# A change to a kernel

A Trainium2 kernel in Tile. Each change is traced through the code before it is run; then its result is given, and at the end why.

## The inputs

The reference program's inputs, by name, type and shape:

~~~text
x: float32 [32, 8, 256, 256]
L0_conv_K_local: float32 [8, 1, 3, 3]
L0_conv_Wp: float32 [128, 8, 3, 3]
L0_conv_bp: float32 [128]
L0_conv_Wu: float32 [8, 128, 1, 1]
L0_conv_bu: float32 [8]
L0_conv_Wg1: float32 [8, 24, 3, 3]
L0_conv_bg1: float32 [8]
L0_conv_Wg2: float32 [8, 8, 1, 1]
L0_conv_bg2: float32 [8]
L1_conv_weight: float32 [8, 8, 3, 3]
L1_conv_bias: float32 [8]
L2_conv_weight: float32 [8, 8, 3, 3]
L2_conv_bias: float32 [8]
L3_conv_weight: float32 [1, 1, 5, 5]
~~~

## The kernel

This version passes the check below.

~~~python
from contextlib import ExitStack
import numpy as np
import concourse.bass as bass
import concourse.tile as tile
from concourse import mybir
from concourse._compat import with_exitstack
F32 = mybir.dt.float32
BF16 = mybir.dt.bfloat16
AF = mybir.ActivationFunctionType
ALU = mybir.AluOpType
AX = mybir.AxisListType
PSUM = bass.MemoryType.PSUM
DRAM = bass.MemoryType.DRAM
P = 128
C = 8
H = W = 256
HB = 16
RB = H // HB
HP, WP = H + 2, W + 2
NPX = RB * W
NCH = NPX // 512
PW = 8
TY, TX = H // RB, W // PW
SY = TY + 1
SN = (TX + 2) * SY + 1
AT = SY + 1
RN = TX * SY - 1
RINGS = (
    (0, 16, PW - 1, PW, -SY, 1, 0),
    (16, 16, 0, PW, SY, 1, 0),
    (32, 8, (RB - 1) * PW, 1, -1 - SY, 3, SY),
    (56, 8, 0, 1, 1 - SY, 3, SY),
)
RING = 80
STEPS = 15
R_, EPS_, BETA_ = 3.9, 0.3, 0.15
FLOOR = -1.0e12
ROUND = 12582912.0
MAX_Q = 127.0
def window(ap, offset, dims):
    return bass.AP(ap.tensor, ap.offset + offset, [list(d) for d in dims])
@with_exitstack
def kernel_body(
    ctx, tc, x, patch, ring, wp, bp, wu, bu, wg1, wga, wgb, bg1, wg2, bg2, w1, b1, w2, b2, w3,
    w3h, eye, gavg, gavr, gsel, out,
):
    nc = tc.nc
    B = x.shape[0]
    keep = ctx.enter_context(tc.tile_pool(name="keep", bufs=1))
    dram = ctx.enter_context(tc.tile_pool(name="dram", bufs=1, space=DRAM))
    small = ctx.enter_context(tc.tile_pool(name="small", bufs=4))
    def const(pool, src, shape, name):
        t = pool.tile(shape, F32, name=name)
        nc.sync.dma_start(t, src)
        return t
    gavg_sb = const(keep, gavg, [P, P], "gavg_sb")
    gavr_sb = const(keep, gavr, [P, P], "gavr_sb")
    gsel_sb = const(keep, gsel, [P, 4], "gsel_sb")
    eye_sb = const(keep, eye, [P, P], "eye_sb")
    ones = keep.tile([P, P], F32, name="ones")
    nc.vector.memset(ones, 1.0)
    stat1 = keep.tile([P, B, 2], F32, name="stat1")
    peak1 = keep.tile([P, B], F32, name="peak1")
    x1_d = [dram.tile([P, NPX], F32, name=f"x1_d{b}") for b in range(B)]
    x3_d = [dram.tile([P, NPX], F32, name=f"x3_d{b}") for b in range(2)]
    def group_stats(psum, bn, dst, avg):
        mv = small.tile([P, 2], F32, name="mv")
        nc.vector.bn_aggr(mv, bn.rearrange("p a b -> p (a b)"))
        ps = psum.tile([P, 512], F32, name="ps")
        nc.tensor.matmul(ps[:, 0:1], avg, mv[:, 0:1], start=True, stop=True)
        nc.vector.tensor_copy(dst[:, 0:1], ps[:, 0:1])
        t = small.tile([P, 4], F32, name="t")
        nc.vector.tensor_tensor(t[:, 0:1], mv[:, 0:1], dst[:, 0:1], ALU.subtract)
        nc.vector.tensor_tensor(t[:, 1:2], t[:, 0:1], t[:, 0:1], ALU.mult)
        nc.vector.tensor_tensor(t[:, 1:2], t[:, 1:2], mv[:, 1:2], ALU.add)
        ps2 = psum.tile([P, 512], F32, name="ps2", tag="ps")
        nc.tensor.matmul(ps2[:, 0:1], avg, t[:, 1:2], start=True, stop=True)
        u = small.tile([P, 4], F32, name="u")
        nc.vector.tensor_scalar(u[:, 0:1], ps2[:, 0:1], 1e-5, None, ALU.add)
        nc.scalar.activation(u[:, 1:2], u[:, 0:1], AF.Sqrt)
        nc.vector.reciprocal(u[:, 2:3], u[:, 1:2])
        nc.vector.tensor_tensor(u[:, 2:3], u[:, 2:3], u[:, 0:1], ALU.mult)
        nc.vector.tensor_tensor(u[:, 3:4], u[:, 2:3], u[:, 1:2], ALU.add)
        nc.vector.tensor_scalar(u[:, 3:4], u[:, 3:4], 0.5, None, ALU.mult)
        nc.vector.reciprocal(dst[:, 1:2], u[:, 3:4])
    def by_group(psum, st):
        sel = small.tile([P, 4, 2], F32, name="sel")
        for j in range(2):
            nc.vector.tensor_scalar(sel[:, :, j], gsel_sb, st[:, j : j + 1], None, ALU.mult)
        ps = psum.tile([P, 512], F32, name="ps")
        nc.tensor.matmul(ps[:, 0:8], ones, sel.rearrange("p a b -> p (a b)"), start=True, stop=True)
        got = small.tile([P, 4, 2], F32, name="got")
        nc.vector.tensor_copy(got.rearrange("p a b -> p (a b)"), ps[:, 0:8])
        return got
    def beside(queue, t, src, q):
        row, long = HB * WP, (HB - 1) * WP - 2
        for i, (p, to, at) in enumerate(((P - C, 1, 0), (0, 0, 1))):
            queue.dma_start(
                t[q + 24 * i : q + 24 * i + 24, :, :].rearrange("p k w -> p (k w)")[
                    :, to * WP : to * WP + long
                ],
                window(src, p * row + at * WP, [[row, C], [1, 3], [1, long]]),
            )
    def top(psum, t, name):
        m = small.tile([P, 1], F32, name=f"m_{name}")
        nc.vector.tensor_reduce(m, t, AX.X, ALU.max, apply_absolute_value=True)
        ps = psum.tile([P, 512], F32, name="ps")
        nc.tensor.matmul(ps[0:1, 0:P], m, eye_sb, start=True, stop=True)
        g = small.tile([1, 1], F32, name=f"g_{name}")
        nc.vector.tensor_reduce(g, ps[0:1, 0:P], AX.X, ALU.max)
        ps2 = psum.tile([P, 512], F32, name="ps2", tag="ps")
        nc.tensor.matmul(ps2[:, 0:1], ones[0:1, :], g, start=True, stop=True)
        got = keep.tile([P, 1], F32, name=f"top_{name}")
        nc.vector.tensor_copy(got, ps2[:, 0:1])
        return got
    with ExitStack() as es:
        wt = es.enter_context(tc.tile_pool(name="wt0", bufs=1))
        dp = es.enter_context(tc.tile_pool(name="drive", bufs=1))
        imp = es.enter_context(tc.tile_pool(name="im", bufs=2))
        qp = es.enter_context(tc.tile_pool(name="quarters", bufs=2))
        hp = es.enter_context(tc.tile_pool(name="h", bufs=3))
        ps_c = es.enter_context(tc.tile_pool(name="ps_c", bufs=3, space=PSUM))
        ps_n = es.enter_context(tc.tile_pool(name="ps_n", bufs=2, space=PSUM))
        psum = es.enter_context(tc.tile_pool(name="ps_a", bufs=3, space=PSUM))
        patch_sb = const(wt, patch, [P, C, P], "patch_sb")
        ring_sb = const(wt, ring, [RING, C, P], "ring_sb")
        wp_sb = const(wt, wp, [72, P], "wp_sb")
        bp_sb = const(wt, bp, [P, 1], "bp_sb")
        wu_sb = const(wt, wu, [P, 4, 32], "wu_sb")
        bu_sb = const(wt, bu, [P, 1], "bu_sb")
        wg1_sb = const(wt, wg1, [P, 3, 3, P], "wg1_sb")
        wga_sb = const(wt, wga, [96, P], "wga_sb")
        wgb_sb = const(wt, wgb, [72, P], "wgb_sb")
        bg1_sb = const(wt, bg1, [P, 1], "bg1_sb")
        wg2_sb = const(wt, wg2, [P, P], "wg2_sb")
        bg2_sb = const(wt, bg2, [P, 1], "bg2_sb")
        for t in (patch_sb, ring_sb):
            flat = t.rearrange("p c m -> p (c m)")
            nc.vector.tensor_scalar(flat, flat, -R_ * (1.0 - BETA_) * EPS_, None, ALU.mult)
        for c in range(C):
            nc.vector.scalar_tensor_tensor(
                patch_sb[:, c, :], eye_sb, -R_ * (1.0 - BETA_) * (1.0 - EPS_), patch_sb[:, c, :],
                ALU.mult, ALU.add,
            )
        xb = wt.tile([P, RB, WP], F32, name="xb")
        nh = wt.tile([P, HB + 2, WP], F32, name="nh")
        zero = wt.tile([C, WP], F32, name="zero")
        hbs = [wt.tile([72, 2, WP], F32, name=f"hb{i}") for i in range(2)]
        states = [wt.tile([P, 4, SN], F32, name=f"state{i}") for i in range(2)]
        rings = [wt.tile([RING, 4, SN], F32, name=f"rings{i}") for i in range(2)]
        for t in (xb, nh, zero, *hbs, *states, *rings):
            nc.gpsimd.memset(t, 0.0)
        xn_d = [dram.tile([C, HP, WP], F32, name=f"xn_d{i}") for i in range(3)]
        xr_d = [dram.tile([P, HB, W], F32, name=f"xr_d{i}") for i in range(3)]
        nr_d = [dram.tile([P, HB, WP], F32, name=f"nr_d{i}") for i in range(3)]
        cr_d = [dram.tile([P, HB, WP], F32, name=f"cr_d{i}") for i in range(3)]
        for t in xn_d:
            nc.sync.dma_start(
                window(t, 0, [[HP * WP, C], [(HP - 1) * WP, 2], [1, WP]]),
                nh[0:C, 0:2, :],
            )
        def inner(c):
            return states[c // 4][:, c % 4, AT : AT + TX * SY].rearrange("p (x y) -> p x y", y=SY)[:, :, 0:TY]
        def spread(half):
            long = 3 * SN + RN
            state = states[half]
            row = state.ap[0][0]
            to = rings[half].rearrange("p c n -> p (c n)")
            for q, n, p, step, far, m, by in RINGS:
                at = p * row + AT + far
                dims = [[step * row, n]] + ([[by, m]] if m > 1 else []) + [[1, long]]
                nc.sync.dma_start(to[q : q + n * m, 0:long], window(state, at, dims))
        def on_rows(t, width):
            return window(t, 0, [[width, P], [C * HB * width, RB], [1, width]])
        def lattice(b):
            xi = xb[:, :, 1 : 1 + W]
            nc.sync.dma_start(xi, x[b].rearrange("c (k r) w -> (c k) r w", k=HB))
            nc.sync.dma_start(
                on_rows(xr_d[b % 3], W), x[b].rearrange("c (k r) w -> (c k) r w", k=HB)
            )
            yield 6
            bn = small.tile([P, RB, 6], F32, name="bn0")
            for r in range(RB):
                nc.vector.bn_stats(bn[:, r, :], xb[:, r, 1 : 1 + W])
            st = small.tile([P, 2], F32, name="st")
            group_stats(psum, bn, st, gavg_sb)
            yield 2
            flat = dp.tile([P, NPX], F32, name="dr")
            nc.vector.tensor_scalar(
                flat.rearrange("p (x r w) -> p r x w", x=TX, r=RB),
                xi.rearrange("p r (x w) -> p r x w", w=PW),
                st[:, 0:1], st[:, 1:2], ALU.subtract, ALU.mult,
            )
            nc.vector.tensor_scalar(xi, xi, st[:, 0:1], st[:, 1:2], ALU.subtract, ALU.mult)
            nc.sync.dma_start(
                window(xn_d[b % 3], WP, [[HP * WP, C], [RB * WP, HB], [1, RB * WP]]),
                xb.rearrange("p r w -> p (r w)"),
            )
            nc.sync.dma_start(on_rows(nr_d[b % 3], WP), xb)
            yield 3
            for t4 in range(TX // 4):
                ps = psum.tile([P, 512], F32, name="ps")
                for j in range(4):
                    nc.tensor.transpose(
                        ps[:, bass.ts(j, P)], flat[:, bass.ts(4 * t4 + j, P)], eye_sb
                    )
                nc.scalar.copy(flat[:, bass.ts(t4, 512)], ps)
                if t4 % 4 == 3:
                    yield 0.5
            dr = flat.rearrange("p (x c y) -> p c x y", x=TX, c=C)
            for c in range(C):
                v = inner(c)
                nc.vector.scalar_tensor_tensor(
                    v, dr[:, c], 1.0, dr[:, c], ALU.subtract, ALU.mult
                )
                if c % 4 == 3:
                    spread(c // 4)
            nc.scalar.mul(flat, flat, BETA_)
            yield 1.5
            for step in range(STEPS):
                for half in range(2):
                    for c in range(4 * half, 4 * half + 4):
                        ps = ps_c.tile([P, 512], F32, name="psc")
                        o = ps.rearrange("p (x y) -> p x y", y=TY)
                        v = inner(c)
                        nc.tensor.matmul(o, patch_sb[:, c, :], v, start=True, stop=False)
                        nc.tensor.matmul(
                            o, ring_sb[:, c, :],
                            rings[half][:, c % 4, 0 : TX * SY].rearrange(
                                "p (x y) -> p x y", y=SY
                            )[:, :, 0:TY],
                            start=False, stop=True,
                        )
                        nc.vector.scalar_tensor_tensor(v, o, FLOOR, dr[:, c], ALU.max, ALU.add)
                        if step < STEPS - 1:
                            nc.vector.scalar_tensor_tensor(v, v, 1.0, v, ALU.subtract, ALU.mult)
                        else:
                            nc.vector.tensor_scalar(
                                dr[:, c], v, 0.0001, 1.0 - 0.0001, ALU.max, ALU.min
                            )
                    if step < STEPS - 1:
                        spread(half)
                    yield 1
            for t4 in range(TX // 4):
                ps = psum.tile([P, 512], F32, name="ps")
                for j in range(4):
                    nc.tensor.transpose(
                        ps[:, bass.ts(j, P)], flat[:, bass.ts(4 * t4 + j, P)], eye_sb
                    )
                nc.vector.tensor_copy(
                    xb[:, :, 1 + 32 * t4 : 33 + 32 * t4].rearrange("p r (x w) -> p r x w", w=PW),
                    ps.rearrange("p (x r w) -> p r x w", x=4, r=RB),
                )
                if t4 % 4 == 3:
                    yield 0.5
            nc.sync.dma_start(on_rows(cr_d[b % 3], WP), xb)
        LATTICE = 11 + 1 + 1.5 + 2 * STEPS + 1
        def beside_blocks(t, src, q, k0, n, pad):
            row = (HB + 2 * pad) * WP
            for i, (p, k) in enumerate(((P - C, k0 - 1), (0, k0 + 1))):
                to = t[q + 24 * i : q + 24 * i + 24, :, :].rearrange("p k w -> p (k w)")
                a, z = max(k, -pad), min(k + n, HB + pad)
                for at, m, source, row_, start in (
                    (a - k, z - a, src, row, p * row + (a + pad) * WP),
                    (0, a - k, zero, WP, 0),
                    (z - k, k + n - z, zero, WP, 0),
                ):
                    if m > 0:
                        long = m * WP - 2
                        nc.scalar.dma_start(
                            to[:, at * WP : at * WP + long],
                            window(source, start, [[row_, C], [1, 3], [1, long]]),
                        )
        def gated(b):
            xn, xr, nr, cr = xn_d[b % 3], xr_d[b % 3], nr_d[b % 3], cr_d[b % 3]
            bn = small.tile([P, NCH, 6], F32, name="bn")
            ext = small.tile([P, 2, NCH], F32, name="ext")
            run = 8 * WP - 2
            def hidden(r2):
                pn = ps_n.tile([P, 512], F32, name="pn")
                late = []
                def second():
                    for hh, r in late:
                        q, i = divmod(r, 4)
                        nc.tensor.matmul(
                            pn[32 * q : 32 * q + 32, :], wu_sb[:, i, :], hh,
                            start=i == 0, stop=i == 3,
                        )
                    late.clear()
                for half in range(2):
                    im = imp.tile([72, 2, 8 * WP], F32, name="im")
                    for dy in range(3):
                        for k in range(2):
                            at = ((2 * r2 + k) * RB + 8 * half + dy) * WP
                            nc.gpsimd.dma_start(
                                im[24 * dy : 24 * dy + 24, k, 0:run],
                                window(xn, at, [[HP * WP, C], [1, 3], [1, run]]),
                            )
                    for rows in ((0, 4, 1, 5), (2, 6, 3, 7)):
                        four = []
                        for i, j in enumerate(rows):
                            ph = psum.tile([P, 512], F32, name="ph", tag="ps")
                            nc.tensor.matmul(
                                ph.rearrange("p (k w) -> p k w", w=W), wp_sb,
                                im[:, :, j * WP : j * WP + W], start=True, stop=True,
                            )
                            hh = hp.tile([P, 512], F32, name="hh", bufs=6)
                            nc.scalar.activation(hh, ph, AF.Relu, bias=bp_sb)
                            four.append((hh, 8 * half + j))
                            if i == 1:
                                second()
                            yield
                        late += four
                second()
                nc.scalar.activation(
                    nh[:, 1 + 2 * r2 : 3 + 2 * r2, 1 : 1 + W],
                    pn.rearrange("p (k w) -> p k w", w=W), AF.Sigmoid, bias=bu_sb,
                )
                if r2 > 0:
                    beside_blocks(hbs[(r2 - 1) % 2], nh, 0, 2 * r2 - 2, 2, 1)
                if r2 == NCH - 1:
                    beside_blocks(hbs[r2 % 2], nh, 0, 2 * r2, 2, 1)
            quarter = {}
            def gate(r2):
                k0 = 2 * r2
                if r2 % 2 == 0:
                    for name, t in (("xq", nr), ("cq", cr)):
                        quarter[name] = qp.tile([P, 4, WP], F32, name=name)
                        nc.scalar.dma_start(quarter[name], t[:, k0 : k0 + 4, :])
                    quarter["ha"] = qp.tile([96, 4, WP], F32, name="ha")
                    for q, t in ((0, nr), (48, cr)):
                        beside_blocks(quarter["ha"], t, q, k0, 4, 0)
                xc = hp.tile([P, 2, W], F32, name="xc", bufs=2)
                nc.scalar.dma_start(xc, xr[:, k0 : k0 + 2, :])
                xq, cq, ha = (
                    quarter[n][:, 2 * (r2 % 2) : 2 * (r2 % 2) + 2, :] for n in ("xq", "cq", "ha")
                )
                pg = ps_n.tile([P, 512], F32, name="pg", tag="pn")
                o = pg.rearrange("p (k w) -> p k w", w=W)
                for s, src in enumerate((xq, cq, nh[:, k0 + 1 : k0 + 3, :])):
                    for dx in range(3):
                        nc.tensor.matmul(
                            o, wg1_sb[:, s, dx, :], src[:, :, dx : dx + W],
                            start=s == dx == 0, stop=False,
                        )
                    yield
                nc.tensor.matmul(o, wga_sb, ha[:, :, 0:W], start=False, stop=False)
                nc.tensor.matmul(o, wgb_sb, hbs[r2 % 2][:, :, 0:W], start=False, stop=True)
                g1 = hp.tile([P, 512], F32, name="g1", tag="gt", bufs=2)
                nc.scalar.activation(g1, pg, AF.Relu, bias=bg1_sb)
                yield
                pq = psum.tile([P, 512], F32, name="pq", tag="ps")
                nc.tensor.matmul(pq, wg2_sb, g1, start=True, stop=True)
                gt = hp.tile([P, 2, W], F32, name="gt", tag="gt", bufs=2)
                nc.scalar.activation(gt.rearrange("p r w -> p (r w)"), pq, AF.Sigmoid, bias=bg2_sb)
                ci = cq[:, :, 1 : 1 + W]
                ni = nh[:, k0 + 1 : k0 + 3, 1 : 1 + W]
                df = hp.tile([P, 2, W], F32, name="df", bufs=1)
                nc.vector.tensor_tensor(df, ci, ni, ALU.subtract)
                nc.vector.tensor_tensor(gt, gt, df, ALU.mult)
                nc.vector.tensor_tensor(gt, gt, ni, ALU.add)
                nc.vector.tensor_tensor(xc, xc, gt, ALU.add)
                flat = xc.rearrange("p k w -> p (k w)")
                nc.vector.bn_stats(bn[:, r2, :], flat)
                nc.vector.tensor_reduce(ext[:, 0, r2 : r2 + 1], flat, AX.X, ALU.max)
                nc.vector.tensor_reduce(ext[:, 1, r2 : r2 + 1], flat, AX.X, ALU.min)
                nc.gpsimd.dma_start(x1_d[b][:, bass.ts(r2, 512)], flat)
                yield
            gates = (None for r2 in range(NCH) for _ in gate(r2))
            for r2 in range(NCH):
                for i, _ in enumerate(hidden(r2)):
                    yield
                    if r2 > 1 and i % 3 == 2:
                        next(gates)
                        yield
            for _ in gates:
                yield
            st = stat1[:, b, :]
            group_stats(psum, bn, st, gavr_sb)
            ext2 = small.tile([P, 2], F32, name="ext2")
            nc.vector.tensor_reduce(ext2[:, 0:1], ext[:, 0, :], AX.X, ALU.max)
            nc.vector.tensor_reduce(ext2[:, 1:2], ext[:, 1, :], AX.X, ALU.min)
            nc.vector.tensor_scalar(ext2, ext2, st[:, 0:1], st[:, 1:2], ALU.subtract, ALU.mult)
            nc.vector.tensor_reduce(peak1[:, b : b + 1], ext2, AX.X, ALU.max, apply_absolute_value=True)
        GATED = NCH * (RB + 5)
        done = 0
        rest = (None for b in range(B) for _ in gated(b))
        for b in range(B):
            at = 0
            for load in lattice(b):
                at += load
                due = ((b - 1.25) * LATTICE + at) * GATED / LATTICE
                while done < due:
                    next(rest)
                    done += 1
        for _ in rest:
            pass
    with ExitStack() as es:
        wt = es.enter_context(tc.tile_pool(name="wt1", bufs=1))
        two = es.enter_context(tc.tile_pool(name="two", bufs=2))
        psum = es.enter_context(tc.tile_pool(name="ps_b", bufs=3, space=PSUM))
        ps_v = es.enter_context(tc.tile_pool(name="ps_v", bufs=5, space=PSUM))
        w1_sb = const(wt, w1, [P, 4, P], "w1_sb")
        b1_sb = const(wt, b1, [P, 1], "b1_sb")
        w2_sb = const(wt, w2, [P, 4, P], "w2_sb")
        b2_sb = const(wt, b2, [P, 1], "b2_sb")
        w3_sb = const(wt, w3, [P, 5, P], "w3_sb")
        w3h_sb = const(wt, w3h, [72, 2, P], "w3h_sb")
        w1f = w1_sb.rearrange("p a b -> p (a b)")
        sc = wt.tile([P, 4], F32, name="sc")
        for j, m in ((0, top(psum, peak1, "x")), (1, top(psum, w1f, "w"))):
            nc.vector.reciprocal(sc[:, j : j + 1], m)
            nc.vector.tensor_scalar(sc[:, j : j + 1], sc[:, j : j + 1], MAX_Q, None, ALU.mult)
        nc.vector.tensor_tensor(sc[:, 2:3], sc[:, 0:1], sc[:, 1:2], ALU.mult)
        nc.vector.reciprocal(sc[:, 3:4], sc[:, 2:3])
        def quantize(dst, t, s):
            nc.vector.tensor_scalar(t, t, s, MAX_Q, ALU.mult, ALU.min)
            nc.vector.tensor_scalar(t, t, -MAX_Q, ROUND, ALU.max, ALU.add)
            nc.scalar.activation(dst, t, AF.Copy, bias=-ROUND)
        w1_bf = wt.tile([P, 4, P], BF16, name="w1_bf")
        quantize(w1_bf.rearrange("p a b -> p (a b)"), w1f, sc[:, 1:2])
        qh = wt.tile([P, HB, WP], BF16, name="qh")
        qb = wt.tile([72, HB, WP], BF16, name="qb")
        xh = wt.tile([P, HB, WP], F32, name="xh")
        xb2 = wt.tile([72, HB, WP], F32, name="xb2")
        xr = wt.tile([P, 2, C, W + 4], F32, name="xr")
        xr2 = wt.tile([72, C, W + 4], F32, name="xr2")
        for t in (qh, qb, xh, xb2, xr, xr2):
            nc.gpsimd.memset(t, 0.0)
        def conv3(src, near, w, i):
            ps = ps_v.tile([P, 512], F32, name="psv")
            o = ps.rearrange("p (k w) -> p k w", w=W)
            for dx in range(3):
                nc.tensor.matmul(
                    o, w[:, dx, :], src[:, 2 * i : 2 * i + 2, dx : dx + W],
                    start=dx == 0, stop=False,
                )
            nc.tensor.matmul(
                o, w[0:72, 3, :], near[:, 2 * i : 2 * i + 2, 0:W], start=False, stop=True
            )
            return ps
        def layer1(b):
            x1 = two.tile([P, NPX], F32, name="x1")
            nc.gpsimd.dma_start(x1, x1_d[b])
            for k in range(4):
                t = two.tile([P, 1024], F32, name="tq")
                nc.vector.tensor_scalar(
                    t, x1[:, bass.ts(k, 1024)], stat1[:, b, 0:1], stat1[:, b, 1:2],
                    ALU.subtract, ALU.mult,
                )
                quantize(
                    qh[:, 4 * k : 4 * k + 4, 1 : 1 + W],
                    t.rearrange("p (r w) -> p r w", w=W), sc[:, 0:1],
                )
            beside(nc.sync, qb, qh, 0)
            x2 = two.tile([P, NPX], F32, name="x2")
            bn = small.tile([P, NCH, 6], F32, name="bn")
            for i in range(NCH):
                ps = conv3(qh, qb, w1_bf, i)
                c = x2[:, bass.ts(i, 512)]
                nc.scalar.activation(c, ps, AF.Identity, bias=b1_sb, scale=sc[:, 3:4])
                nc.vector.tensor_tensor(c, c, x1[:, bass.ts(i, 512)], ALU.add)
                nc.vector.bn_stats(bn[:, i, :], c)
            st = small.tile([P, 2], F32, name="st2")
            group_stats(psum, bn, st, gavr_sb)
            return x2, st
        def layer2(b, x2, st):
            nc.vector.tensor_scalar(
                xh[:, :, 1 : 1 + W], x2.rearrange("p (k w) -> p k w", w=W),
                st[:, 0:1], st[:, 1:2], ALU.subtract, ALU.mult,
            )
            beside(nc.sync, xb2, xh, 0)
            bn = small.tile([P, NCH, 6], F32, name="bn")
            for i in range(NCH):
                ps = conv3(xh, xb2, w2_sb, i)
                c = x2[:, bass.ts(i, 512)]
                nc.vector.scalar_tensor_tensor(c, ps, b2_sb, c, ALU.add, ALU.add)
                nc.vector.bn_stats(bn[:, i, :], c)
            x3 = x3_d[b % 2]
            nc.gpsimd.dma_start(x3, x2)
            st3 = small.tile([P, 2], F32, name="st3")
            group_stats(psum, bn, st3, gavr_sb)
            gs = by_group(psum, st3)
            y = two.tile([P, 2, C, W], F32, name="y")
            for k in range(HB):
                nc.gpsimd.dma_start(
                    y[RB * (k % 8) : RB * (k % 8) + RB, k // 8, :, :],
                    window(x3, k * W, [[C * NPX, RB], [NPX, C], [1, W]]),
                )
            return y, gs
        def layer3(b, y, gs):
            for g in range(4):
                for k in range(2):
                    nc.vector.tensor_scalar(
                        xr[:, k, 2 * g : 2 * g + 2, 2 : 2 + W], y[:, k, 2 * g : 2 * g + 2, :],
                        gs[:, g, 0:1], gs[:, g, 1:2], ALU.subtract, ALU.mult,
                    )
            wide = C * (W + 4)
            for k, p, other in ((0, 0, 1), (1, P - 2, 0)):
                nc.sync.dma_start(
                    xr2[10 * k : 10 * k + 10].rearrange("p c w -> p (c w)")[:, 0 : wide - 4],
                    window(xr, (2 * p + other) * wide, [[2 * wide, 2], [1, 5], [1, wide - 4]]),
                )
            for g in range(4):
                for k in range(2):
                    ps = ps_v.tile([P, 512], F32, name="psv")
                    o = ps.rearrange("p (c w) -> p c w", w=W)
                    for dx in range(5):
                        nc.tensor.matmul(
                            o, w3_sb[:, dx, :], xr[:, k, 2 * g : 2 * g + 2, dx : dx + W],
                            start=dx == 0, stop=False,
                        )
                    nc.tensor.matmul(
                        o, w3h_sb[:, k, :], xr2[:, 2 * g : 2 * g + 2, 0:W],
                        start=False, stop=True,
                    )
                    c = y[:, k, 2 * g : 2 * g + 2, :]
                    nc.vector.tensor_tensor(c, o, c, ALU.add)
            for k in range(2):
                nc.sync.dma_start(
                    out[b, :, k * P : (k + 1) * P, :].rearrange("c p w -> p c w"), y[:, k, :, :]
                )
        twos, threes = {}, {}
        for b in range(B + 3):
            if b >= 3:
                layer3(b - 3, *threes.pop(b - 3))
            if 1 <= b <= B:
                threes[b - 1] = layer2(b - 1, *twos.pop(b - 1))
            if b < B:
                twos[b] = layer1(b)
def laid_out(inputs):
    f = np.float32
    K = inputs["L0_conv_K_local"]
    rows = np.arange(P)
    w3 = np.zeros((P, 5, P), f)
    w3h = np.zeros((72, 2, P), f)
    k5 = inputs["L3_conv_weight"][0, 0]
    patch = np.zeros((P, C, P), f)
    ring = np.zeros((RING, C, P), f)
    for m in rows:
        for dy in range(3):
            for dx in range(3):
                y, x = m // PW + dy - 1, m % PW + dx - 1
                far = (-SY if x < 0 else SY if x >= PW else 0) + (-1 if y < 0 else y >= RB)
                p = y % RB * PW + x % PW
                if far == 0:
                    patch[p, :, m] = K[:, 0, dy, dx]
                for q, n, p0, step, far0, count, by in RINGS:
                    for j in range(count):
                        i, off = divmod(p - p0, step)
                        if far0 + j * by == far and off == 0 and 0 <= i < n:
                            ring[q + i * count + j, :, m] = K[:, 0, dy, dx]
    for dy in range(5):
        for m in rows:
            k = m + dy - 2
            if k < 0:
                w3h[10 + 5 * (k + 2) : 15 + 5 * (k + 2), 1, m] = k5[dy]
            elif k >= P:
                w3h[5 * (k - P) : 5 * (k - P) + 5, 0, m] = k5[dy]
            else:
                w3[k, :, m] = k5[dy]
    def on_rows(w):
        o, i = w.shape[:2]
        a = np.zeros((RB, i, 3, RB, o), f)
        for r in range(RB):
            for dy in range(3):
                if 0 <= r + dy - 1 < RB:
                    a[r + dy - 1, :, :, r, :] = w[:, :, dy, :].transpose(1, 2, 0)
        return a.reshape(RB * i, 3, RB * o)
    def beside(w):
        o, i = w.shape[:2]
        a = np.zeros((2, i, 3, RB, o), f)
        a[0, :, :, 0, :] = w[:, :, 0, :].transpose(1, 2, 0)
        a[1, :, :, RB - 1, :] = w[:, :, 2, :].transpose(1, 2, 0)
        return a.reshape(6 * i, RB * o)
    def whole(w):
        a = np.zeros((P, 4, P), f)
        a[:, 0:3] = on_rows(w)
        a[0 : 6 * w.shape[1], 3] = beside(w)
        return a
    def per_row(v):
        return np.tile(v, RB)[:, None]
    Wg1 = inputs["L0_conv_Wg1"]
    parts = [Wg1[:, C * s : C * s + C] for s in range(3)]
    wgb = np.zeros((72, P), f)
    wgb[0:48] = beside(parts[2])
    wu = np.zeros((P, 4, 4, C), f)
    for r in range(4):
        wu[:, r, r] = inputs["L0_conv_Wu"][:, :, 0, 0].T
    wg2 = np.zeros((RB, C, RB, C), f)
    for r in range(RB):
        wg2[r, :, r, :] = inputs["L0_conv_Wg2"][:, :, 0, 0].T
    pair = np.arange(P) % C // 2
    gavr = (pair[:, None] == pair).astype(f) / f(32)
    gavg = np.zeros((P, P), f)
    gsel = np.zeros((P, 4), f)
    for g in range(4):
        gavg[32 * g : 32 * g + 32, 32 * g : 32 * g + 32] = 1 / 32
        gsel[2 * g, g] = 1
    arrays = dict(
        x=inputs["x"],
        patch=patch,
        ring=ring,
        wp=inputs["L0_conv_Wp"].transpose(2, 1, 3, 0).reshape(72, P),
        bp=inputs["L0_conv_bp"][:, None],
        wu=wu.reshape(P, 4, 4 * C),
        bu=per_row(inputs["L0_conv_bu"]),
        wg1=np.stack([on_rows(w) for w in parts], 1),
        wga=np.concatenate([beside(w) for w in parts[:2]]),
        wgb=wgb,
        bg1=per_row(inputs["L0_conv_bg1"]),
        wg2=wg2.reshape(P, P),
        bg2=per_row(inputs["L0_conv_bg2"]),
        w1=whole(inputs["L1_conv_weight"]),
        b1=per_row(inputs["L1_conv_bias"]),
        w2=whole(inputs["L2_conv_weight"]),
        b2=per_row(inputs["L2_conv_bias"]),
        w3=w3,
        w3h=w3h,
        eye=np.eye(P, dtype=f),
        gavg=gavg,
        gavr=gavr,
        gsel=gsel,
    )
    return {k: np.ascontiguousarray(v) for k, v in arrays.items()}
def program(arrays):
    import concourse.bacc as bacc
    nc = bacc.Bacc("TRN2", target_bir_lowering=False, num_devices=1)
    args = {
        name: nc.dram_tensor(f"in_{name}", a.shape, F32, kind="ExternalInput").ap()
        for name, a in arrays.items()
    }
    out = nc.dram_tensor("out", arrays["x"].shape, F32, kind="ExternalOutput").ap()
    with tile.TileContext(nc) as tc:
        kernel_body(tc, **args, out=out)
    return nc
def kernel(**inputs):
    from concourse.bass_utils import run_bass_kernel_spmd
    arrays = laid_out({k: np.asarray(v) for k, v in inputs.items()})
    nc = program(arrays)
    r = run_bass_kernel_spmd(nc, [{f"in_{k}": a for k, a in arrays.items()}], core_ids=[0])
    return r.results[0]["out"]
~~~

## The check

Each version is built for the chip and then run in the instruction-level simulator with its race detector on. The run must end, and the outputs must be finite and agree with the reference within bounds. A version can fail by a data race, a semaphore race, a deadlock, NaN or inf, wrong values, a read of memory that it has not written, or a refusal by the build. The simulator fills memory that was never written with NaN and refuses most reads of bytes that still belong to an earlier tile. Tile gives a tile its slot at its first write; tiles of one tag take their slots in the order in which the code first writes them, while other ready work may be reordered; a deadlock over slots is found when the kernel is built.

## Change 1, to the kernel above

~~~diff
--- before.py
+++ after.py
@@ -32,6 +32,9 @@
     (56, 8, 0, 1, 1 - SY, 3, SY),
 )
 RING = 80
+CP = 6
+HALF = CP // 2
+RQ = 4
 STEPS = 15
 R_, EPS_, BETA_ = 3.9, 0.3, 0.15
 FLOOR = -1.0e12
@@ -41,7 +44,7 @@
     return bass.AP(ap.tensor, ap.offset + offset, [list(d) for d in dims])
 @with_exitstack
 def kernel_body(
-    ctx, tc, x, patch, ring, wp, bp, wu, bu, wg1, wga, wgb, bg1, wg2, bg2, w1, b1, w2, b2, w3,
+    ctx, tc, x, patch, ring, taps, pick, wp, bp, wu, bu, wg1, wga, wgb, bg1, wg2, bg2, w1, b1, w2, b2, w3,
     w3h, eye, gavg, gavr, gsel, out,
 ):
     nc = tc.nc
@@ -122,8 +125,10 @@
         ps_c = es.enter_context(tc.tile_pool(name="ps_c", bufs=3, space=PSUM))
         ps_n = es.enter_context(tc.tile_pool(name="ps_n", bufs=2, space=PSUM))
         psum = es.enter_context(tc.tile_pool(name="ps_a", bufs=3, space=PSUM))
-        patch_sb = const(wt, patch, [P, C, P], "patch_sb")
-        ring_sb = const(wt, ring, [RING, C, P], "ring_sb")
+        patch_sb = const(wt, patch, [P, CP, P], "patch_sb")
+        ring_sb = const(wt, ring, [RING, CP, P], "ring_sb")
+        taps_sb = const(wt, taps, [P, 9], "taps_sb")
+        pick_sb = const(wt, pick, [P, P], "pick_sb")
         wp_sb = const(wt, wp, [72, P], "wp_sb")
         bp_sb = const(wt, bp, [P, 1], "bp_sb")
         wu_sb = const(wt, wu, [P, 4, 32], "wu_sb")
@@ -137,7 +142,11 @@
         for t in (patch_sb, ring_sb):
             flat = t.rearrange("p c m -> p (c m)")
             nc.vector.tensor_scalar(flat, flat, -R_ * (1.0 - BETA_) * EPS_, None, ALU.mult)
-        for c in range(C):
+        nc.vector.tensor_scalar(taps_sb, taps_sb, -R_ * (1.0 - BETA_) * EPS_, None, ALU.mult)
+        nc.vector.tensor_scalar(
+            taps_sb[:, 4:5], taps_sb[:, 4:5], -R_ * (1.0 - BETA_) * (1.0 - EPS_), None, ALU.add
+        )
+        for c in range(CP):
             nc.vector.scalar_tensor_tensor(
                 patch_sb[:, c, :], eye_sb, -R_ * (1.0 - BETA_) * (1.0 - EPS_), patch_sb[:, c, :],
                 ALU.mult, ALU.add,
@@ -146,9 +155,10 @@
         nh = wt.tile([P, HB + 2, WP], F32, name="nh")
         zero = wt.tile([C, WP], F32, name="zero")
         hbs = [wt.tile([72, 2, WP], F32, name=f"hb{i}") for i in range(2)]
-        states = [wt.tile([P, 4, SN], F32, name=f"state{i}") for i in range(2)]
-        rings = [wt.tile([RING, 4, SN], F32, name=f"rings{i}") for i in range(2)]
-        for t in (xb, nh, zero, *hbs, *states, *rings):
+        states = [wt.tile([P, HALF, SN], F32, name=f"state{i}") for i in range(2)]
+        rings = [wt.tile([RING, HALF, SN], F32, name=f"rings{i}") for i in range(2)]
+        strip = wt.tile([P, RQ + 2, WP], F32, name="strip")
+        for t in (xb, nh, zero, *hbs, *states, *rings, strip):
             nc.gpsimd.memset(t, 0.0)
         xn_d = [dram.tile([C, HP, WP], F32, name=f"xn_d{i}") for i in range(3)]
         xr_d = [dram.tile([P, HB, W], F32, name=f"xr_d{i}") for i in range(3)]
@@ -160,9 +170,9 @@
                 nh[0:C, 0:2, :],
             )
         def inner(c):
-            return states[c // 4][:, c % 4, AT : AT + TX * SY].rearrange("p (x y) -> p x y", y=SY)[:, :, 0:TY]
+            return states[c // HALF][:, c % HALF, AT : AT + TX * SY].rearrange("p (x y) -> p x y", y=SY)[:, :, 0:TY]
         def spread(half):
-            long = 3 * SN + RN
+            long = (HALF - 1) * SN + RN
             state = states[half]
             row = state.ap[0][0]
             to = rings[half].rearrange("p c n -> p (c n)")
@@ -172,9 +182,25 @@
                 nc.sync.dma_start(to[q : q + n * m, 0:long], window(state, at, dims))
         def on_rows(t, width):
             return window(t, 0, [[width, P], [C * HB * width, RB], [1, width]])
+        def edges():
+            nc.sync.dma_start(strip[2:P, 0, 1 : 1 + W], strip[0 : P - 2, RQ, 1 : 1 + W])
+            nc.sync.dma_start(strip[0 : P - 2, RQ + 1, 1 : 1 + W], strip[2:P, 1, 1 : 1 + W])
         def lattice(b):
             xi = xb[:, :, 1 : 1 + W]
             nc.sync.dma_start(xi, x[b].rearrange("c (k r) w -> (c k) r w", k=HB))
+            d2 = dp.tile([P, RQ, W], F32, name="d2")
+            acc = dp.tile([P, RQ, W], F32, name="acc")
+            nc.sync.dma_start(
+                d2.rearrange("p r w -> p (r w)"),
+                window(x, (b * C + CP) * H * W, [[RQ * W, H // RQ], [H * W, 2], [1, RQ * W]]),
+            )
+            own = strip[:, 1 : 1 + RQ, 1 : 1 + W]
+            def tap(dy, dx):
+                nc.vector.scalar_tensor_tensor(
+                    acc, strip[:, dy : dy + RQ, dx : dx + W],
+                    taps_sb[:, 3 * dy + dx : 3 * dy + dx + 1],
+                    d2 if dy == 1 and dx == 0 else acc, ALU.mult, ALU.add,
+                )
             nc.sync.dma_start(
                 on_rows(xr_d[b % 3], W), x[b].rearrange("c (k r) w -> (c k) r w", k=HB)
             )
@@ -197,6 +223,14 @@
                 xb.rearrange("p r w -> p (r w)"),
             )
             nc.sync.dma_start(on_rows(nr_d[b % 3], WP), xb)
+            ps = psum.tile([P, 512], F32, name="ps")
+            nc.tensor.matmul(ps[:, 0:2], pick_sb, st, start=True, stop=True)
+            st2 = small.tile([P, 2], F32, name="st2")
+            nc.vector.tensor_copy(st2, ps[:, 0:2])
+            nc.vector.tensor_scalar(d2, d2, st2[:, 0:1], st2[:, 1:2], ALU.subtract, ALU.mult)
+            nc.vector.scalar_tensor_tensor(own, d2, 1.0, d2, ALU.subtract, ALU.mult)
+            nc.scalar.mul(d2, d2, BETA_)
+            edges()
             yield 3
             for t4 in range(TX // 4):
                 ps = psum.tile([P, 512], F32, name="ps")
@@ -208,25 +242,27 @@
                 if t4 % 4 == 3:
                     yield 0.5
             dr = flat.rearrange("p (x c y) -> p c x y", x=TX, c=C)
-            for c in range(C):
+            for c in range(CP):
                 v = inner(c)
                 nc.vector.scalar_tensor_tensor(
                     v, dr[:, c], 1.0, dr[:, c], ALU.subtract, ALU.mult
                 )
-                if c % 4 == 3:
-                    spread(c // 4)
+                if c % HALF == HALF - 1:
+                    spread(c // HALF)
             nc.scalar.mul(flat, flat, BETA_)
             yield 1.5
+            for dx in range(3):
+                tap(1, dx)
             for step in range(STEPS):
                 for half in range(2):
-                    for c in range(4 * half, 4 * half + 4):
+                    for c in range(HALF * half, HALF * half + HALF):
                         ps = ps_c.tile([P, 512], F32, name="psc")
                         o = ps.rearrange("p (x y) -> p x y", y=TY)
                         v = inner(c)
                         nc.tensor.matmul(o, patch_sb[:, c, :], v, start=True, stop=False)
                         nc.tensor.matmul(
                             o, ring_sb[:, c, :],
-                            rings[half][:, c % 4, 0 : TX * SY].rearrange(
+                            rings[half][:, c % HALF, 0 : TX * SY].rearrange(
                                 "p (x y) -> p x y", y=SY
                             )[:, :, 0:TY],
                             start=False, stop=True,
@@ -240,6 +276,21 @@
                             )
                     if step < STEPS - 1:
                         spread(half)
+                    if half == 0:
+                        for dy in (0, 2):
+                            for dx in range(3):
+                                tap(dy, dx)
+                        if step < STEPS - 1:
+                            nc.vector.tensor_scalar(acc, acc, FLOOR, None, ALU.max)
+                            nc.vector.scalar_tensor_tensor(own, acc, 1.0, acc, ALU.subtract, ALU.mult)
+                            edges()
+                        else:
+                            nc.vector.tensor_scalar(
+                                own, acc, 0.0001, 1.0 - 0.0001, ALU.max, ALU.min
+                            )
+                    elif step < STEPS - 1:
+                        for dx in range(3):
+                            tap(1, dx)
                     yield 1
             for t4 in range(TX // 4):
                 ps = psum.tile([P, 512], F32, name="ps")
@@ -248,12 +299,27 @@
                         ps[:, bass.ts(j, P)], flat[:, bass.ts(4 * t4 + j, P)], eye_sb
                     )
                 nc.vector.tensor_copy(
-                    xb[:, :, 1 + 32 * t4 : 33 + 32 * t4].rearrange("p r (x w) -> p r x w", w=PW),
-                    ps.rearrange("p (x r w) -> p r x w", x=4, r=RB),
+                    xb[0 : HB * CP, :, 1 + 32 * t4 : 33 + 32 * t4].rearrange(
+                        "p r (x w) -> p r x w", w=PW
+                    ),
+                    ps[0 : HB * CP].rearrange("p (x r w) -> p r x w", x=4, r=RB),
                 )
                 if t4 % 4 == 3:
                     yield 0.5
-            nc.sync.dma_start(on_rows(cr_d[b % 3], WP), xb)
+            nc.sync.dma_start(
+                window(cr_d[b % 3], 0, [[WP, HB * CP], [C * HB * WP, RB], [1, WP]]), xb[0 : HB * CP]
+            )
+            row = HB * WP
+            for q in range(HB // RQ):
+                for c in range(2):
+                    at = (C * RQ * q + CP + c) * row
+                    nc.sync.dma_start(
+                        window(cr_d[b % 3], at, [[WP, HB], [C * row, RQ], [1, WP]]),
+                        window(
+                            strip, (2 * q + c) * (RQ + 2) * WP + WP,
+                            [[8 * (RQ + 2) * WP, HB], [WP, RQ], [1, WP]],
+                        ),
+                    )
         LATTICE = 11 + 1 + 1.5 + 2 * STEPS + 1
         def beside_blocks(t, src, q, k0, n, pad):
             row = (HB + 2 * pad) * WP
@@ -535,8 +601,8 @@
     w3 = np.zeros((P, 5, P), f)
     w3h = np.zeros((72, 2, P), f)
     k5 = inputs["L3_conv_weight"][0, 0]
-    patch = np.zeros((P, C, P), f)
-    ring = np.zeros((RING, C, P), f)
+    patch = np.zeros((P, CP, P), f)
+    ring = np.zeros((RING, CP, P), f)
     for m in rows:
         for dy in range(3):
             for dx in range(3):
@@ -544,12 +610,12 @@
                 far = (-SY if x < 0 else SY if x >= PW else 0) + (-1 if y < 0 else y >= RB)
                 p = y % RB * PW + x % PW
                 if far == 0:
-                    patch[p, :, m] = K[:, 0, dy, dx]
+                    patch[p, :, m] = K[:CP, 0, dy, dx]
                 for q, n, p0, step, far0, count, by in RINGS:
                     for j in range(count):
                         i, off = divmod(p - p0, step)
                         if far0 + j * by == far and off == 0 and 0 <= i < n:
-                            ring[q + i * count + j, :, m] = K[:, 0, dy, dx]
+                            ring[q + i * count + j, :, m] = K[:CP, 0, dy, dx]
     for dy in range(5):
         for m in rows:
             k = m + dy - 2
@@ -601,6 +667,8 @@
         x=inputs["x"],
         patch=patch,
         ring=ring,
+        taps=np.tile(K[CP:, 0].reshape(2, 9), (P // 2, 1)),
+        pick=np.repeat((np.arange(P) == HB * CP)[:, None], P, 1).astype(f),
         wp=inputs["L0_conv_Wp"].transpose(2, 1, 3, 0).reshape(72, P),
         bp=inputs["L0_conv_bp"][:, None],
         wu=wu.reshape(P, 4, 4 * C),
~~~

### Trace

1. Hunks in order.
   - Constants: `CP = 6`, `HALF = 3`, `RQ = 4`.
   - Signature: gains `taps`, `pick`.
   - Constants in SBUF: `patch_sb` and `ring_sb` shrink to 6 channels; `taps_sb` [128,9] and `pick_sb` [128,128] are new, and the taps are scaled.
   - State: `states` and `rings` hold 3 channels each; `strip` [128,6,258] is new and zeroed.
   - `inner` and `spread`: regrouped by `HALF`. `edges()` adds two SBUF DMAs.
   - `lattice`: new `d2`, `acc` (pool `drive`, bufs=1), `tap`, one PSUM tile of tag `ps`, and `st2` in `small`.
   - Step loop: PE handles 6 channels, VectorE handles 2 by taps.
   - Output: `xb[0:96]` plus eight DMAs from `strip` to `cr_d`.
   - Host: `patch`, `ring`, `taps`, `pick`.

2. Geometry. RB=16, PW=8, TX=32, TY=16, SY=17, SN=34*17+1=579, AT=18, RN=543. In `spread`, `long` = 2*579+543 = 1701. The lowest start is AT-1-SY = 0. The highest is AT+1+SY = 36, ending at 1737 = 3*579, exactly the row of a 3-channel state. The ring matmul reads up to index 31*17+15 = 542, inside the 543 written. The last channel of each half satisfies `c % HALF == HALF - 1` at c=2 and c=5, so both spreads run before step 0. Nothing goes out of bounds.

3. Space. Removed: patch and ring 2048 B, states and rings 4*579*4 = 9264 B, so 11312. Added: pick 512, taps about 64, strip 6192, `d2` and `acc` 8192, so 14960; `st2` shares the slots of the tag `st2` that `small` already has. Growth is about 3.6 KiB. The large parts are wt about 88.2 KB, drive 24.6, im 33.0, quarters 24.8, h 22.5, keep 2.5 and small about 4: near 200 KB. The Trainium skill's SBUF page gives about 208 KiB usable, leaving over 12 KB. PSUM pools stay at 3+2+3 = 8 banks, since the new tile shares tag `ps`.

4. Loading `d2`. The source dims are [[1024,64],[65536,2],[1,1024]] from channel 6. Partition p = 2k+c therefore holds rows 4k..4k+3 of channel 6+c, and 64*2 matches the 128 destination partitions. Last trip: k=63, c=1 ends at 63*1024+65536+1024 = 131072, the end of the two channels. `taps` row p is `K[6 + p % 2]`, the same order.

5. Are the statistics right for these partitions? `st` lives on partition c*16+k, and `gavg` averages blocks of 32, so channels 6 and 7 share partitions 96 to 127. `pick` is one in row 96 for every column, so `ps[m, 0:2] = st[96, :]`. Both columns of `st` are written by `group_stats` before the matmul. The start matmul writes columns 0:2, and only those are copied to `st2`. The normalisation then matches the old path.

6. Halo. `edges()` copies row RQ of partition p-2 into row 0 of p, and row 1 of p+2 into row 5 of p. Since p±2 is the neighbouring block of the same channel, the neighbours are correct. Partitions 0 and 1 row 0, 126 and 127 row 5, and columns 0 and 257 are never written after the memset, giving the zero border. Source and destination rows differ within each DMA, so neither reads what it writes.

7. Taps. `tap(dy, dx)` reads `strip[:, dy:dy+4, dx:dx+256]`; output row i sees stored row i+dy, which is image row i+dy-1, matching the host's `m // PW + dy - 1`. Index 4 is the centre and gets the extra `-R_(1-BETA_)(1-EPS_)`. Operands are [128,4,256] fp32 in SBUF starting at partition 0, so the VectorE hang over differing quadrants does not arise, and the scalar is a [P,1] fp32.

8. Loop by hand. Before step 0, `tap(1,0)` sets `acc` from `d2` (already scaled by `BETA_` after `own` used it), then taps (1,1), (1,2). Step 0 half 0 adds the six outer taps, floors, writes `own` = (acc-1)*acc and calls `edges()`; half 1 starts the next sum from the new `own`. Step 7 repeats this. Step 14 half 0 adds the outer taps and clamps into `own`; its half 1 adds nothing. That is 15 updates, equal to the PE channels. Could a tap read an old halo, or `own` be rewritten while an edge DMA still reads it? All accesses name the tile `strip`, so Tile records the RAW and WAR edges and places semaphores that cover the DMA's completion.

9. Overflow. The floor is now applied after adding the drive, a change negligible at 1e12. `own` reaches about 1e24 and the weighted sum stays near 1e25, far below fp32 range. A large positive sum would square without a bound, but the PE path has the same upper behaviour. The sum order changes; 15 map steps amplify rounding somewhat, as the old PE order already did, leaving a small numerical risk.

10. Channels 6 and 7 in `flat`. They are still transposed and scaled, but only `ps[0:96]` goes back, into `xb[0:96]`. Partitions 96 to 127 of `xb` keep normalised input, and the output DMA reads only `xb[0:96]`. For the next image the load rewrites all interior columns.

11. Output layout. `cr_d` stores (r, c, k) at ((8r+c)*16+k)*258. The main DMA covers c below 6. For q, c the strip source begins at partition 2q+c and steps 8 partitions in dim 0, thus block 4k+q, whose rows are 16k+4q+r'. Destination `at` = (32q+6+c)*16*258 plus k*258 plus r'*8*16*258, which is r = 4q+r'. Trip q=0,c=0 reads partitions 0,8..120; q=3,c=1 reads 7..127. All 32 missing (r, c) rows are written, with zero side columns. Dim 0 alone selects SBUF partitions, as the SBUF page of the Trainium skill demands.

12. Reuse. `d2` is last read by `tap(1,0)` of step 13 and `acc` by the final clamp, so the next lattice's bufs=1 slots come free without needing a later tile. The new `ps` tile closes with the `st2` copy before any yield. `cr_d[b % 3]` gains writers in the same tile, all issued before the gated reads of image b; Tile orders them. The yields still sum to `LATTICE`.

13. Host. `K[:CP, 0, dy, dx]` has 6 values for `patch[p, :, m]` and `ring[...]`. Both new arrays are [128,9] and [128,128] and reach `kernel_body` by name.

14. Forecast: a pass. The riskiest new access is the `strip` halo exchanged by DMA between tap groups; `edges()` right after the `own` write, tracked on one tile, closes it. Residual doubt rests on rounding and on a builder rule not printed.

Verdict before the run: it passes the check (chance of passing: 88 in 100).

### Result

The version passed the check. It also gave the right result on a Trainium2 chip.

## Why change 1 passed

A near version produced NaN or inf:

~~~text
NonfiniteError: strip_180 has 118349 nonfinite elements, 90.29312133789063%
~~~

From that version to this one:

~~~diff
--- before.py
+++ after.py
@@ -282,4 +282,5 @@
                                 tap(dy, dx)
                         if step < STEPS - 1:
+                            nc.vector.tensor_scalar(acc, acc, FLOOR, None, ALU.max)
                             nc.vector.scalar_tensor_tensor(own, acc, 1.0, acc, ALU.subtract, ALU.mult)
                             edges()
~~~

The easiest place to break was the iteration itself. Each step forms `(acc - 1) * acc` and weights it by negatively scaled taps. The start value is a normalised input that is not confined to 0..1, so a value outside drives the sum negative. The next product is then roughly its square, and the magnitude about squares each step. Fp32 ends near 3.4e38, so a few such steps overflow, and 14 products are formed after the start.

`nc.vector.tensor_scalar(acc, acc, FLOOR, None, ALU.max)` stops this. With `acc` held at or above -1e12, the product from the negative side is about 1e24 at most, and its weighted sum remains finite. The next floor returns that sum to -1e12. The last step needs no separate floor, because its clamp to 0.0001 does the work. The PE channels have the same guard in `scalar_tensor_tensor(v, o, FLOOR, dr[:, c], ALU.max, ALU.add)`. The upper side depends on the signs of `K`, which are not printed.

The near version lacks only that line. Its message counts 118349 nonfinite elements at 90.293 %, so the total is 131072 = 128 * 4 * 256. That is the size of `own`, which the next instruction writes in `strip`. The rule comes from the code's arithmetic and the message.

The trace in hindsight. The forecast was right. Step 9 decided it: it noted the floor, `own` near 1e24 and a finite weighted sum. It treated the floor as a small reordering matter and did not say that without it the values overflow. Step 14 then named the halo exchange as the riskiest access, although the near version failed on the missing floor. Step 9's rounding doubt is settled by the passing check and the right chip result. Its remark on a large positive sum rests on the signs of `K`, which are not printed; the run shows no overflow for these inputs. Step 14's doubt about an unprinted builder rule is settled by the build.

To carry over. When part of an iterated quadratic map moves to another engine, check that every bound in the old fused instruction, such as the `max` with `FLOOR`, is applied to the new accumulator before it is squared, and follow the magnitude over the steps.
